# A change to a kernel

A Trainium2 kernel in raw Bass. Each change is traced through the code before it is run; then its result is given, and at the end why.

## The inputs

From the reference program:

~~~python
kernel_name = 'mk_seq_preln_d1_jaxref_r4_3d0f44'
_drawn_inputs = setup_inputs
def setup_inputs(seed: int=0):
    np.random.seed(seed)
    _w = jnp.asarray
    def _L0_attn_setup():
        import jax, jax.numpy as jnp
        import numpy as np
        HIDDEN = 1024
        NUM_HEADS = 32
        HEAD_DIM = HIDDEN // NUM_HEADS
        def _fp8_roundtrip(x):
            return x.astype(jnp.float8_e4m3fn).astype(jnp.float32)
        key = jax.random.key(seed)
        ks = jax.random.split(key, 10)
        B, S = (2, 1024)
        hidden_states = jax.random.normal(ks[0], (B, S, HIDDEN), dtype=jnp.float32)
        scale = 0.02
        def lin(kw, kb):
            w = jax.random.normal(kw, (HIDDEN, HIDDEN), dtype=jnp.float32) * scale
            b = jax.random.normal(kb, (HIDDEN,), dtype=jnp.float32) * scale
            return (w, b)
        wq, bq = lin(ks[1], ks[2])
        wk, bk = lin(ks[3], ks[4])
        wv, bv = lin(ks[5], ks[6])
        wl, bl = lin(ks[7], ks[8])
        wq, bq = (_fp8_roundtrip(wq), _fp8_roundtrip(bq))
        wk, bk = (_fp8_roundtrip(wk), _fp8_roundtrip(bk))
        wv, bv = (_fp8_roundtrip(wv), _fp8_roundtrip(bv))
        return {'hidden_states': hidden_states, 'wq': wq, 'bq': bq, 'wk': wk, 'bk': bk, 'wv': wv, 'bv': bv, 'wl': wl, 'bl': bl}
    _L0_attn_in = _L0_attn_setup()
    def _L0_ffn_setup():
        import jax, jax.numpy as jnp
        import numpy as np
        B, S, D_IN, D_OUT = (2, 512, 1024, 1024)
        E, K, R = (8, 2, 16)
        SCALING = 32.0 / 16.0
        key = jax.random.key(seed)
        ks = jax.random.split(key, 6)
        x = jax.random.normal(ks[0], (B, S, D_IN), dtype=jnp.float32)
        gate_w = jax.random.normal(ks[1], (E, D_IN), dtype=jnp.float32) * 0.02
        base_w = jax.random.normal(ks[2], (D_OUT, D_IN), dtype=jnp.float32) * 0.02
        base_b = jax.random.normal(ks[3], (D_OUT,), dtype=jnp.float32) * 0.02
        lora_A = jax.random.normal(ks[4], (E, R, D_IN), dtype=jnp.float32) * 0.02
        lora_B = jax.random.normal(ks[5], (E, D_OUT, R), dtype=jnp.float32) * 0.02
        return {'x': x, 'gate_w': gate_w, 'base_w': base_w, 'base_b': base_b, 'lora_A': lora_A, 'lora_B': lora_B}
    _L0_ffn_in = _L0_ffn_setup()
    _d = {'L0_attn_hidden_states': _L0_attn_in['hidden_states'], 'L0_attn_wq': _L0_attn_in['wq'], 'L0_attn_bq': _L0_attn_in['bq'], 'L0_attn_wk': _L0_attn_in['wk'], 'L0_attn_bk': _L0_attn_in['bk'], 'L0_attn_wv': _L0_attn_in['wv'], 'L0_attn_bv': _L0_attn_in['bv'], 'L0_attn_wl': _L0_attn_in['wl'], 'L0_attn_bl': _L0_attn_in['bl'], 'L0_ffn_gate_w': _L0_ffn_in['gate_w'], 'L0_ffn_base_w': _L0_ffn_in['base_w'], 'L0_ffn_base_b': _L0_ffn_in['base_b'], 'L0_ffn_lora_A': _L0_ffn_in['lora_A'], 'L0_ffn_lora_B': _L0_ffn_in['lora_B']}
    _x0 = _d['L0_attn_hidden_states']
    _d['L0_attn_hidden_states'] = jax.random.normal(jax.random.fold_in(jax.random.key(seed), 1), (2, 2048, 1024), dtype=_x0.dtype)
    del _x0
    return _d
def setup_inputs(seed=0):
    import zlib
    import numpy as np
    out = dict(_drawn_inputs(seed))
    spreads = {}
    factors = {'L0_attn_bq': 31.796, 'L0_attn_bk': 25.72, 'L0_attn_bv': 8.0, 'L0_ffn_base_b': 3.589}
    for name, (base, spread) in spreads.items():
        noise = np.random.default_rng([zlib.crc32(name.encode()), seed]).standard_normal(out[name].shape)
        drawn = base * np.exp(spread * noise) if base else spread * noise
        out[name] = jnp.asarray(drawn.astype(out[name].dtype))
    for name, factor in factors.items():
        out[name] = (out[name] * factor).astype(out[name].dtype)
    return out
~~~

## The kernel

This version passes the check below. Parts that the changes do not touch are left out, as marked.

~~~python
from contextlib import ExitStack
import concourse.bass as bass
from concourse import mybir
P = 128
QD = 32
NQ = P // QD
HID = 1024
HEADS = 32
HD = HID // HEADS
assert HD == QD and HEADS == QD
KC = HID // P
HALF = 512
NB = HID // HALF
EXPERTS = 8
RANK = 16
ER = EXPERTS * RANK
AG = ER + EXPERTS
# ... lines 18 to 20 left out
W_SCALE_EXP = 14
SCORE_SCALE = 1.0 / float(HD) ** 0.5
ALU = mybir.AluOpType
ACT = mybir.ActivationFunctionType
AX = mybir.AxisListType
F32 = mybir.dt.float32
F16 = mybir.dt.float16
I32 = mybir.dt.int32
# ... lines 29 to 34 stand in the diff
        def sb(name, shape, dt=F32):
            return ctx.enter_context(nc.sbuf_tensor(name, shape, dt))
        def ps(name, shape, dt=F32):
# ... lines 38 to 45 stand in the diff
        bias = {g: sb(f"bias_{g}", [P, HID]) for g in GROUPS}
        ident = sb("ident", [P, P])
        expert_no = sb("expert_no", [P, EXPERTS])
# ... lines 49 to 55 stand in the diff
        w_clamped = sb("w_clamped", [P, NG])
        w_exp = sb("w_exp", [P, NG], I32)
        w_scale_bits = sb("w_scale_bits", [P, NG], I32)
        w_undo_bits = sb("w_undo_bits", [P, NG], I32)
        w_scale = w_scale_bits[:, :].bitcast(F32)
        w_undo = w_undo_bits[:, :].bitcast(F32)
        lora_scale0 = sb("lora_scale0", [P, 1])
        lora_scale = sb("lora_scale", [P, 1])
        block_diag_len = QD * P
        work = sb("work", [P, block_diag_len + 9 * HID])
        at = [0]
        def carve(n):
# ... lines 68 to 75 stand in the diff
        soft = carve(HID)
        pt = carve(HID)
        assert at[0] == KC * HID
        ld = carve(HID)
        xn = carve(HID)
# ... lines 81 to 89 stand in the diff
        turned3 = turned.rearrange("p (t c) -> p t c", t=QD)
        x_hi = sb("x_hi", [P, KC, P], F16)
        x_lo = sb("x_lo", [P, KC, P], F16)
        x2_hi = sb("x2_hi", [P, KC, P], F16)
        x2_lo = sb("x2_lo", [P, KC, P], F16)
        low = sb("low", [P, ER])
        low_t = sb("low_t", [P, P])
        stats = sb("stats", [P, 2, 2, 6])
# ... lines 98 to 104 left out
        logits = sb("logits", [P, EXPERTS])
# ... lines 106 to 109 left out
        e2 = sb("e2", [P, 1])
        e_sum = sb("e_sum", [P, 1])
        w1 = sb("w1", [P, 1])
        w2 = sb("w2", [P, 1])
        hot1 = sb("hot1", [P, EXPERTS])
        hot2 = sb("hot2", [P, EXPERTS])
        w_full = sb("w_full", [P, EXPERTS])
        acc = [ps(f"acc{i}", [P, HALF]) for i in range(3)]
# ... lines 118 to 124 stand in the diff
        consts_set = sem("consts_set")
        sum_chunk = sem("sum_chunk")
        max_part = sem("max_part")
        max_all = sem("max_all")
        scale_step = sem("scale_step")
        scale_ready = sem("scale_ready")
# ... lines 131 to 136 stand in the diff
        flag_ready = sem("flag_ready")
        w_lo_done = sem("w_lo_done")
        diag_zero = sem("diag_zero")
        lora_scaled = sem("lora_scaled")
        ld_loaded = sem("ld_loaded")
        res_loaded = sem("res_loaded")
        y_stored = sem("y_stored")
        mv1 = sem("mv1")
        var1 = sem("var1")
        root1 = sem("root1")
        rstd1 = sem("rstd1")
        xn1_ready = sem("xn1_ready")
# ... lines 149 to 151 left out
        k_acc = sem("k_acc")
        q_acc = sem("q_acc")
        v_acc = sem("v_acc")
        k_biased = sem("k_biased")
        q_biased = sem("q_biased")
        v_biased = sem("v_biased")
# ... lines 158 to 179 left out
        x2t_done = sem("x2t_done")
# ... lines 181 to 188 left out
        e_summed = sem("e_summed")
        w1_ready = sem("w1_ready")
        w2_ready = sem("w2_ready")
        hots_ready = sem("hots_ready")
        full_ready = sem("full_ready")
        low_ready = sem("low_ready")
        low_turned = sem("low_turned")
        lowt_ready = sem("lowt_ready")
# ... lines 197 to 202 stand in the diff
            return ap[bass.ds(t * P, P), :]
        def pipeline(eng, step, tail):
            step(0, prev=False, nxt=True)
            with eng.Fori(1, T - 1) as t:
                step(t, prev=True, nxt=True)
            step(T - 1, prev=True, nxt=False)
            tail(T)
# ... lines 210 to 229 stand in the diff
                sp.wait_ge(base_free, 2 * p + 4)
                sp.dma_start(rows(out, p), y).then_inc(y_stored, 16)
            def step(t, prev, nxt):
                if prev and nxt:
                    sp.wait_ge(xn1_ready, t + 1)
                    sp.dma_start(ld, rows(x, t + 1)).then_inc(ld_loaded, 16)
                if prev:
                    sp.wait_ge(x1_ready, t)
                    sp.dma_start(res, rows(x, t)).then_inc(res_loaded, 16)
                    store(t - 1)
            pipeline(sp, step, lambda t: store(t - 1))
            sp.wait_ge(y_stored, 16 * (T + 1))
        @block.gpsimd
        def _(pool):
            def root(t, i, mv_ready, var_ready, root_ready, rstd_ready):
                pool.wait_ge(mv_ready, t + 1)
                nc.gpsimd.tensor_tensor(var[:, i:i + 1], mv[:, i, 1:2], eps[:, :], ALU.add).then_inc(var_ready, 1)
                pool.wait_ge(var_ready, t + 1)
                nc.gpsimd.tensor_tensor(root_var[:, i:i + 1], var[:, i:i + 1], pow_half[:, :],
                                        ALU.pow).then_inc(root_ready, 1)
                pool.wait_ge(root_ready, t + 1)
                nc.gpsimd.tensor_tensor(rstd[:, i:i + 1], root_var[:, i:i + 1], x_scale[:, :],
                                        ALU.mult).then_inc(rstd_ready, 1)
            nc.gpsimd.memset(ident[:, :], 0.0).then_inc(ident_zero, 1)
            pool.wait_ge(ident_zero, 1)
            nc.gpsimd.affine_select(out=ident[:, :], in_=ident[:, :], compare_op=ALU.not_equal, fill=1.0, base=0,
                                    pattern=[[-1, P]], channel_multiplier=1).then_inc(consts_set, 1)
            for e in range(EXPERTS):
                nc.gpsimd.memset(expert_no[:, e:e + 1], float(e)).then_inc(consts_set, 1)
            nc.gpsimd.memset(eps[:, :], LN_EPS).then_inc(consts_set, 1)
            nc.gpsimd.memset(pow_half[:, :], -0.5).then_inc(consts_set, 1)
            nc.gpsimd.memset(x_scale[:, :], 2.0 ** X_SCALE_EXP).then_inc(consts_set, 1)
# ... lines 262 to 271 stand in the diff
            def base_bias(p):
# ... lines 273 to 284 stand in the diff
                    norm2(t - 1)
                pool.drain()
                pool.wait_ge(diag_zero, 1)
                pool.wait_ge(qt_ready, t + 1)
                if prev:
                    pool.wait_ge(ctx_acc, t)
                spread(qdiag_ready)
                if prev:
                    base_bias(t - 1)
                else:
                    pool.wait_ge(lo_flagged, 1)
                    nc.gpsimd.partition_all_reduce(lo_flag_all[:, :], lo_flag[:, :], P, RMAX).then_inc(lo_reduced, 1)
                pool.drain()
                pool.wait_ge(diag_zero, 1)
                pool.wait_ge(vt_ready, t + 1)
                pool.wait_ge(scored, t + 1)
                spread(vdiag_ready)
            def tail(t):
                norm2(t - 1)
                base_bias(t - 1)
# ... lines 305 to 318 stand in the diff
                    act.wait_ge(done, 2 * t + h + 1)
                    c = KC // 2
                    nc.scalar.copy(dst[:, h * c:(h + 1) * c, :],
# ... lines 322 to 334 stand in the diff
                nc.scalar.activation(e2[:, :], gap[:, :], ACT.Exp).then_inc(e2_ready, 1)
            def low_copy(p):
                act.wait_ge(low_turned, p + 1)
                nc.scalar.copy(low_t[:, :], low_ps[:, 0:P]).then_inc(lowt_ready, 1)
            def step(t, prev, nxt):
                act.wait_ge(qt_ready, t + 1)
# ... lines 341 to 346 stand in the diff
                if nxt:
                    act.wait_ge(v_acc, 2 * t + 2)
                    rows_hi(t + 1, x_hi, xt_done, xhi_ready)
                if prev:
                    low_copy(t - 1)
                act.wait_ge(shifted, t + 1)
                nc.scalar.activation(soft, soft, ACT.Exp, scale=SCORE_SCALE).then_inc(exped, 1)
                act.wait_ge(vt_ready, t + 1)
                act.wait_ge(scored, t + 1)
                spread(vdiag_ready)
            def tail(t):
                rows_hi(t - 1, x2_hi, x2t_done, x2hi_ready)
                gate_exp(t - 1)
                low_copy(t - 1)
            pipeline(act, step, tail)
        @block.vector
# ... lines 363 to 369 stand in the diff
                dve.wait_ge(max_all, j + 1)
                nc.vector.tensor_scalar(w_clamped[:, j:j + 1], w_max[:, j:j + 1], 2.0 ** -90, None,
                                        ALU.max).then_inc(scale_step, 1)
                dve.wait_ge(scale_step, 2 * j + 1)
                nc.vector.tensor_single_scalar(w_exp[:, j:j + 1], w_clamped[:, j:j + 1].bitcast(I32), 0x7F800000,
                                               ALU.bitwise_and).then_inc(scale_step, 1)
                dve.wait_ge(scale_step, 2 * j + 2)
                nc.vector.tensor_scalar(w_scale_bits[:, j:j + 1], w_exp[:, j:j + 1], -1.0,
                                        float((W_SCALE_EXP + 254) << 23), ALU.mult, ALU.add).then_inc(scale_ready, 1)
                nc.vector.tensor_scalar(w_undo_bits[:, j:j + 1], w_exp[:, j:j + 1],
# ... lines 380 to 417 stand in the diff
            def ln_stats(i, src, mean_ready):
                for h in range(2):
                    nc.vector.bn_stats(stats[:, i, h, :], src[:, h * HALF:(h + 1) * HALF])
                dve.drain()
                nc.vector.bn_aggr(mv[:, i, :], stats[:, i, :, :].rearrange("p a b -> p (a b)")).then_inc(mean_ready, 1)
            def normalise(t, i, src, rstd_ready, ready):
                dve.wait_ge(rstd_ready, t + 1)
                nc.vector.tensor_scalar(xn, src, mv[:, i, 0:1], rstd[:, i:i + 1], ALU.subtract,
                                        ALU.mult).then_inc(ready, 1)
            def rows_lo(t, dst, hi, hi_ready, ready):
                c = KC // 2
                for h in range(2):
                    dve.wait_ge(hi_ready, 2 * t + h + 1)
                    nc.vector.tensor_tensor(dst[:, h * c:(h + 1) * c, :],
                                            turn_ps[:, h * HALF:(h + 1) * HALF].rearrange("p (k n) -> p k n", k=c),
                                            hi[:, h * c:(h + 1) * c, :], ALU.subtract).then_inc(ready, 1)
            def add_bias(t, n, g, j, bank, acc_done, biased):
                dve.wait_ge(acc_done, 2 * t + n + 1)
                s = slice(n * HALF, (n + 1) * HALF)
                nc.vector.scalar_tensor_tensor(out=ev[:, s], in0=acc[bank][:, :], scalar=w_undo[:, j:j + 1],
                                               in1=bias[g][:, s], op0=ALU.mult, op1=ALU.add).then_inc(biased, 1)
            ev_heads = ev.rearrange("p (h d) -> p h d", h=HEADS)
            dve.wait_ge(ld_loaded, 16)
# ... lines 441 to 453 stand in the diff
                dve.wait_ge(best_ready, p + 1)
                nc.vector.tensor_tensor(gap[:, :], best[:, 1:2], best[:, 0:1], ALU.subtract).then_inc(gap_ready, 1)
                nc.vector.max_index(best_at[:, :], best[:, :], logits[:, :]).then_inc(best_found, 1)
                dve.wait_ge(best_found, p + 1)
                nc.vector.tensor_copy(best_no[:, :], best_at[:, :]).then_inc(no_ready, 1)
                dve.wait_ge(e2_ready, p + 1)
                nc.vector.tensor_scalar(e_sum[:, :], e2[:, :], 1.0, None, ALU.add).then_inc(e_summed, 1)
                dve.wait_ge(e_summed, p + 1)
                nc.vector.reciprocal(w1[:, :], e_sum[:, :]).then_inc(w1_ready, 1)
                dve.wait_ge(w1_ready, p + 1)
                nc.vector.tensor_tensor(w2[:, :], e2[:, :], w1[:, :], ALU.mult).then_inc(w2_ready, 1)
                dve.wait_ge(no_ready, p + 1)
                nc.vector.tensor_scalar(hot1[:, :], expert_no[:, :], best_no[:, 0:1], w1[:, 0:1], ALU.is_equal,
                                        ALU.mult).then_inc(hots_ready, 1)
                dve.wait_ge(w2_ready, p + 1)
                nc.vector.tensor_scalar(hot2[:, :], expert_no[:, :], best_no[:, 1:2], w2[:, 0:1], ALU.is_equal,
                                        ALU.mult).then_inc(hots_ready, 1)
                dve.wait_ge(hots_ready, 2 * p + 2)
                nc.vector.tensor_tensor(w_full[:, :], hot1[:, :], hot2[:, :], ALU.add).then_inc(full_ready, 1)
                dve.wait_ge(full_ready, p + 1)
                nc.vector.scalar_tensor_tensor(
                    out=low[:, :].rearrange("p (e r) -> p e r", e=EXPERTS),
                    in0=acc[0][:, 0:ER].rearrange("p (e r) -> p e r", e=EXPERTS), scalar=lora_scale[:, 0:1],
                    in1=w_full[:, :].unsqueeze(2).to_broadcast([P, EXPERTS, RANK]),
                    op0=ALU.mult, op1=ALU.mult).then_inc(low_ready, 1)
            def finish(p, n):
                s = slice(n * HALF, (n + 1) * HALF)
# ... lines 481 to 487 stand in the diff
                nc.vector.transpose(ev_heads, attn_ps[:, :].rearrange("p (t h) -> p h t", t=QD)
                                    ).then_inc(ctx_turned, 1)
                dve.wait_ge(ctx_turned, p + 1)
                dve.wait_ge(res_loaded, 16 * (p + 1))
                dve.wait_ge(base_free, 2 * p + 2)
                nc.vector.tensor_tensor(x1, ev, res, ALU.add).then_inc(x1_ready, 1)
                dve.wait_ge(x1_ready, p + 1)
            def norm2(p):
# ... lines 496 to 506 stand in the diff
                nc.vector.transpose(kt.rearrange("p (t h) -> p h t", t=QD), ev_heads).then_inc(kt_ready, 1)
                dve.wait_ge(kt_ready, t + 1)
# ... lines 509 to 519 stand in the diff
                nc.vector.transpose(turned.rearrange("p (t h) -> p h t", t=QD), ev_heads).then_inc(qt_ready, 1)
# ... lines 521 to 537 stand in the diff
                                    ev.rearrange("p (h d) -> p d h", h=HEADS)).then_inc(vt_ready, 1)
                dve.wait_ge(vt_ready, t + 1)
                if prev:
                    gating(t - 1)
                if nxt:
                    dve.wait_ge(v_acc, 2 * t + 2)
                    rows_lo(t + 1, x_lo, x_hi, xhi_ready, xlo_ready)
                if not prev:
                    flag_low_parts()
                dve.wait_ge(scored, t + 1)
                scores = attn_ps[:, :].rearrange("p (t c) -> p t c", t=QD)
                s3 = soft.rearrange("p (t c) -> p t c", t=QD)
                nc.vector.tensor_reduce(top[:, :], scores, AX.X, ALU.max).then_inc(top_ready, 1)
# ... lines 551 to 558 stand in the diff
                nc.vector.reciprocal(inv[:, :], den[:, :]).then_inc(inv_ready, 1)
# ... lines 560 to 565 stand in the diff
                nc.vector.transpose(pt, soft).then_inc(pt_ready, 1)
                if prev:
                    finish(t - 1, 1)
                else:
                    publish_flag()
                dve.wait_ge(pt_ready, t + 1)
            def tail(t):
                attention_end(t - 1)
                ln_stats(1, x1, mv2)
                norm2(t - 1)
                rows_lo(t - 1, x2_lo, x2_hi, x2hi_ready, x2lo_ready)
                gating(t - 1)
                dve.wait_ge(y_stored, 16 * t)
                finish(t - 1, 0)
                finish(t - 1, 1)
            pipeline(dve, step, tail)
        @block.tensor
        def _(pe):
            pe.wait_ge(consts_set, EXPERTS + 4)
            def turn_rows(t, xn_ready, done):
                pe.wait_ge(xn_ready, t + 1)
                for k in range(KC):
                    mm = nc.tensor.transpose(turn_ps[:, k * P:(k + 1) * P], xn[:, k * P:(k + 1) * P], ident[:, :])
                    if k % (KC // 2) == KC // 2 - 1:
                        mm.then_inc(done, 1)
            def attend_one(moving, i):
                return nc.tensor.matmul(attn_ps[:, i * QD:(i + 1) * QD], diag[:, i, :],
                                        moving[:, i * QD:(i + 1) * QD], start=True, stop=True)
            def project(t, g, n, bank, done, any_low, moving=None, first=0, attended=None):
                cols = slice(n * HALF, (n + 1) * HALF)
                dst = acc[bank][:, :]
                for k in range(KC):
                    nc.tensor.matmul(dst, x_hi[:, k, :], w_hi[g][:, k, cols], start=(k == 0), stop=False)
                    if moving is not None:
                        attend_one(moving, first + k)
                if any_low is None:
                    for k in range(KC):
                        nc.tensor.matmul(dst, x_hi[:, k, :], w_lo[g][:, k, cols], start=False, stop=False)
                else:
                    with pe.If(any_low > 0):
                        for k in range(KC):
                            nc.tensor.matmul(dst, x_hi[:, k, :], w_lo[g][:, k, cols], start=False, stop=False)
                for k in range(KC):
                    mm = nc.tensor.matmul(dst, x_lo[:, k, :], w_hi[g][:, k, cols], start=False, stop=(k == KC - 1))
                    if k == KC - 1:
                        mm.then_inc(done, 1)
                    if moving is not None:
# ... lines 613 to 618 stand in the diff
                dst = acc[0][:, 0:AG]
                for k in range(KC):
                    nc.tensor.matmul(dst, x2_hi[:, k, :], ag_hi[:, k, :], start=(k == 0), stop=False)
                    nc.tensor.matmul(dst, x2_hi[:, k, :], ag_lo[:, k, :], start=False, stop=False)
                    mm = nc.tensor.matmul(dst, x2_lo[:, k, :], ag_hi[:, k, :], start=False, stop=(k == KC - 1))
                mm.then_inc(ag_acc, 1)
            def turn_low(p):
                pe.wait_ge(low_ready, p + 1)
                nc.tensor.transpose(low_ps[:, 0:P], low[:, :], ident[:, :]).then_inc(low_turned, 1)
            def dense(n, moving=None, tokens=range(0)):
                cols = slice(n * HALF, (n + 1) * HALF)
                dst = acc[1 + n][:, :]
                parts = ((x2_hi, w_hi["base"]), (x2_hi, w_lo["base"]), (x2_lo, w_hi["base"]))
# ... lines 632 to 639 left out
            def dense_lora(p):
                pe.wait_ge(lowt_ready, p + 1)
                for n in range(NB):
                    nc.tensor.matmul(acc[1 + n][:, :], low_t[:, :], lora_up[:, n * HALF:(n + 1) * HALF],
                                     start=False, stop=True).then_inc(base_acc, 1)
            def context_ready(p):
                pe.wait_ge(vdiag_ready, NQ * (p + 1))
                pe.wait_ge(pt_ready, p + 1)
            turn_rows(0, xn1_ready, xt_done)
            any_low = [None]
            def step(t, prev, nxt):
# ... lines 651 to 657 stand in the diff
                if prev:
                    pe.wait_ge(base_free, 2 * t - 1)
                    context_ready(t - 1)
                project(t, "k", 1, 1, k_acc, any_low[0], moving=pt if prev else None)
# ... lines 662 to 679 stand in the diff
                if nxt:
                    if prev:
                        pe.wait_ge(x2lo_ready, 2 * t)
                    turn_rows(t + 1, xn1_ready, xt_done)
                pe.wait_ge(kt_ready, t + 1)
                pe.wait_ge(qdiag_ready, NQ * (t + 1))
                if prev:
                    pe.wait_ge(ctx_turned, t)
                    pe.wait_ge(v_biased, 2 * t + 1)
                    dense(0, kt, range(3 * KC))
                    turn_low(t - 1)
                    pe.wait_ge(v_biased, 2 * t + 2)
                    dense(1, kt, range(3 * KC, QD))
                    dense_lora(t - 1)
                else:
# ... lines 695 to 700 stand in the diff
                context_ready(t - 1)
                for i in range(QD):
                    small = attend_one(pt, i)
                small.then_inc(ctx_acc, 1)
                turn_rows(t - 1, xn2_ready, x2t_done)
                pe.wait_ge(low_ready, t - 1)
                experts(t - 1)
# ... lines 708 to 713 left out
def kernel(**inputs):
# ... lines 715 to 720 left out
    B, S, D = x.shape
    arrays = {
# ... lines 723 to 725 left out
        "agT_dram": np.concatenate([get("L0_ffn_lora_A").reshape(ER, D).T, get("L0_ffn_gate_w").T], axis=1),
        "lora_b_dram": get("L0_ffn_lora_B").transpose(0, 2, 1).reshape(ER, D),
# ... lines 728 to 731 left out
    args = [nc.dram_tensor(n, a.shape, mybir.dt.from_np(a.dtype), kind="ExternalInput").ap()
# ... lines 733 to 737 left out
~~~

## The check

Each version is built for the chip and then run in the instruction-level simulator with its race detector on. The run must end, and the outputs must be finite and agree with the reference within bounds. A version can fail by a data race, a semaphore race, a deadlock, NaN or inf, wrong values, a read of memory that it has not written, or a refusal by the build. The simulator fills memory that was never written with NaN and refuses most reads of bytes that still belong to an earlier tile.

## Change 1, to the kernel above

~~~diff
--- before.py
+++ after.py
@@ -29,6 +29,8 @@
 U32 = mybir.dt.uint32
 RMAX = bass.bass_isa.ReduceOp.max
 GROUPS = ("k", "q", "v", "base")
+MATRICES = ("k", "ag", "q", "v", "base")
+K_, AG_, Q_, V_, BASE_ = range(len(MATRICES))
 def block_kernel(nc, x, wT, agT, lora_b, biases, out):
     T = x.shape[0] // P
     with ExitStack() as ctx:
@@ -38,8 +40,12 @@
             return ctx.enter_context(nc.psum_tensor(name, shape, dt))
         def sem(name):
             return ctx.enter_context(nc.semaphore(name))
-        w_hi = {g: sb(f"w_hi_{g}", [P, KC, HID], F16) for g in GROUPS}
-        w_lo = {g: sb(f"w_lo_{g}", [P, KC, HID], F16) for g in GROUPS}
+        w_hi = {g: sb(f"w_hi_{g}", [P, KC, HID], F16) for g in ("k", "q")}
+        w_lo = {g: sb(f"w_lo_{g}", [P, KC, HID], F16) for g in ("k", "q")}
+        v_parts = sb("v_parts", [P, 2, KC, HID], F16)
+        base_parts = sb("base_parts", [P, KC, 2, HID], F16)
+        w_hi["v"], w_lo["v"] = v_parts[:, 0, :, :], v_parts[:, 1, :, :]
+        w_hi["base"], w_lo["base"] = base_parts[:, :, 0, :], base_parts[:, :, 1, :]
         ag_hi = sb("ag_hi", [P, KC, AG], F16)
         ag_lo = sb("ag_lo", [P, KC, AG], F16)
         lora_up = sb("lora_up", [P, HID])
@@ -49,7 +55,7 @@
         eps = sb("eps", [P, 1])
         pow_half = sb("pow_half", [P, 1])
         x_scale = sb("x_scale", [P, 1])
-        NG = len(GROUPS) + 1
+        NG = len(MATRICES)
         w_chunk_sum = sb("w_chunk_sum", [P, NG, KC])
         w_part_max = sb("w_part_max", [P, NG])
         w_max = sb("w_max", [P, NG])
@@ -68,8 +74,6 @@
             at[0] += n
             return work[:, at[0] - n:at[0]]
         stage = work[:, 0:KC * HID].rearrange("p (k n) -> p k n", k=KC)
-        ag_stage = work[:, 0:KC * AG].rearrange("p (k n) -> p k n", k=KC)
-        AG_CHUNKS = -(-KC * AG // HID)
         diag = carve(block_diag_len).rearrange("p (t c) -> p t c", t=QD)
         res = carve(HID)
         x1 = carve(HID)
@@ -81,9 +85,21 @@
         ev = carve(HID)
         kt = carve(HID)
         turned = carve(HID)
+        ag_stage = work[:, at[0] - 2 * HID:at[0] - 2 * HID + KC * AG].rearrange("p (k n) -> p k n", k=KC)
+        assert KC * AG <= 2 * HID
+        q_stage = v_parts[:, :, :, :].rearrange("p a k n -> p (a k n)").bitcast(F32).rearrange(
+            "p (k n) -> p k n", k=KC)
+        base_slots = base_parts[:, :, :, :].rearrange("p k a n -> p (k a n)").bitcast(F32).rearrange(
+            "p (k n) -> p k n", k=KC)
+        HK = KC // 2
+        staged = {"k": [stage[:, k, :] for k in range(KC)],
+                  "ag": [ag_stage[:, k, :] for k in range(KC)],
+                  "q": [q_stage[:, k, :] for k in range(KC)],
+                  "v": [stage[:, k, :] for k in range(KC)],
+                  "base": [base_slots[:, HK + k, :] if k < HK else stage[:, k, :] for k in range(KC)]}
+        order = {g: [*range(KC)] if g in ("ag", "base") else [*range(HK, KC), *range(HK)] for g in MATRICES}
         y = kt
-        lo_bits = sb("lo_bits", [P, 3])
-        lo_float = sb("lo_float", [P, 1])
+        lo_top = sb("lo_top", [P, 1])
         lo_flag = sb("lo_flag", [P, 1])
         lo_flag_all = sb("lo_flag_all", [P, 1])
         lo_flag_int = sb("lo_flag_int", [P, 1], I32)
@@ -118,7 +134,7 @@
         turn_ps = ps("turn_ps", [P, HID])
         attn_ps = ps("attn_ps", [P, HID])
         low_ps = ps("low_ps", [P, HALF])
-        w_loaded = [sem(f"w_loaded{k}") for k in range(KC)]
+        w_loaded = {g: [sem(f"w_{g}_loaded{k}") for k in range(KC)] for g in GROUPS}
         ag_loaded = sem("ag_loaded")
         const_loaded = sem("const_loaded")
         ident_zero = sem("ident_zero")
@@ -131,6 +147,7 @@
         undo_ready = sem("undo_ready")
         w_hi_act = sem("w_hi_act")
         w_hi_dve = sem("w_hi_dve")
+        lo_squared = sem("lo_squared")
         lo_step = sem("lo_step")
         lo_flagged = sem("lo_flagged")
         lo_reduced = sem("lo_reduced")
@@ -197,6 +214,7 @@
         base_acc = sem("base_acc")
         base_free = sem("base_free")
         block = ctx.enter_context(nc.Block())
+        ACT_QUADRANTS, POOL_QUADRANTS = (0, 1, 2), (3,)
         ACT_HI = 5
         n_split = NG * KC
         def rows(ap, t):
@@ -210,20 +228,24 @@
         @block.sync
         def _(sp):
             sp.dma_start(ld, rows(x, 0)).then_inc(ld_loaded, 16)
-            for j in range(len(GROUPS)):
-                for k in range(KC):
-                    if j:
-                        sp.wait_ge(w_lo_done, (j - 1) * KC + k + 1)
-                    sp.dma_start(stage[:, k, :], wT[j, k * P:(k + 1) * P, :]).then_inc(w_loaded[k], 16)
-                if j == 0:
-                    for b, g in enumerate(GROUPS):
-                        sp.dma_start(bias[g][:, :], biases[b:b + 1, :].to_broadcast([P, HID])).then_inc(
-                            const_loaded, 16)
-                    sp.dma_start(lora_up[:, :], lora_b).then_inc(const_loaded, 16)
-                    sp.wait_ge(xn1_ready, 1)
-                    sp.dma_start(ld, rows(x, 1)).then_inc(ld_loaded, 16)
-            sp.wait_ge(w_lo_done, (len(GROUPS) - 1) * KC + AG_CHUNKS)
+            def load(g):
+                src = wT[GROUPS.index(g)]
+                for k in order[g]:
+                    if g == "v":
+                        sp.wait_ge(w_lo_done, order["k"].index(k) + 1)
+                    elif g == "base" and k >= HK:
+                        sp.wait_ge(w_lo_done, V_ * KC + order["v"].index(k) + 1)
+                    sp.dma_start(staged[g][k], src[k * P:(k + 1) * P, :]).then_inc(w_loaded[g][k], 16)
+            load("k")
             sp.dma_start(ag_stage, agT.rearrange("(k p) n -> p k n", p=P)).then_inc(ag_loaded, 16)
+            load("q")
+            for b, g in enumerate(GROUPS):
+                sp.dma_start(bias[g][:, :], biases[b:b + 1, :].to_broadcast([P, HID])).then_inc(const_loaded, 16)
+            sp.dma_start(lora_up[:, :], lora_b).then_inc(const_loaded, 16)
+            sp.wait_ge(xn1_ready, 1)
+            sp.dma_start(ld, rows(x, 1)).then_inc(ld_loaded, 16)
+            load("v")
+            load("base")
             sp.wait_ge(w_lo_done, n_split)
             sp.dma_start(res, rows(x, 0)).then_inc(res_loaded, 16)
             def store(p):
@@ -262,10 +284,14 @@
             pool.wait_ge(consts_set, EXPERTS + 4)
             root(0, 0, mv1, var1, root1, rstd1)
             for j in range(NG):
+                if j == BASE_:
+                    pool.wait_ge(xn1_ready, 1)
+                    root(1, 0, mv1, var1, root1, rstd1)
+                    pool.wait_ge(w_lo_done, BASE_ * KC)
+                    nc.gpsimd.memset(diag, 0.0).then_inc(diag_zero, 1)
+                    pool.drain()
                 pool.wait_ge(max_part, j + 1)
                 nc.gpsimd.partition_all_reduce(w_max[:, j:j + 1], w_part_max[:, j:j + 1], P, RMAX).then_inc(max_all, 1)
-            pool.wait_ge(w_lo_done, n_split)
-            nc.gpsimd.memset(diag, 0.0).then_inc(diag_zero, 1)
             pool.wait_ge(const_loaded, 16 * (len(GROUPS) + 1))
             def norm2(p):
                 root(p, 1, mv2, var2, root2, rstd2)
@@ -273,12 +299,12 @@
                 pool.wait_ge(xn2_ready, p + 1)
                 nc.gpsimd.tensor_tensor(x1, x1, bias["base"][:, :], ALU.add).then_inc(x1_biased, 1)
             def spread(ready):
-                for g in (2, 3):
+                for g in POOL_QUADRANTS:
                     s = slice(g * QD, (g + 1) * QD)
                     nc.gpsimd.tensor_copy(diag[s, :, s], turned3[s, :, :]).then_inc(ready, 1)
                     pool.drain()
             def step(t, prev, nxt):
-                if nxt:
+                if prev and nxt:
                     pool.wait_ge(xn1_ready, t + 1)
                     root(t + 1, 0, mv1, var1, root1, rstd1)
                 if prev:
@@ -305,14 +331,26 @@
             pipeline(pool, step, tail)
         @block.scalar
         def _(act):
-            def prepare(j, staged, hi, loaded, count):
-                for k in range(KC):
-                    act.wait_ge(loaded[k], count)
-                    nc.scalar.activation(hi[:, k, :], staged[:, k, :], ACT.Abs,
+            magnitudes = [part[:, :, :].rearrange("p k n -> p (k n)") for part in (x2_hi, x2_lo)]
+            def sums(g):
+                j = MATRICES.index(g)
+                for i, k in enumerate(order[g]):
+                    if g == "ag":
+                        act.wait_ge(ag_loaded, 16)
+                    else:
+                        act.wait_ge(w_loaded[g][k], 16)
+                    n = j * KC + i
+                    if n >= 2:
+                        act.wait_ge(sum_chunk, n - 1)
+                    nc.scalar.activation(magnitudes[n % 2][:, 0:staged[g][k].shape[-1]], staged[g][k], ACT.Abs,
                                          accum_out=w_chunk_sum[:, j, k:k + 1]).then_inc(sum_chunk, 1)
+            def high_parts(g, hi):
+                j = MATRICES.index(g)
                 act.wait_ge(scale_ready, j + 1)
-                for k in range(ACT_HI):
-                    nc.scalar.activation(hi[:, k, :], staged[:, k, :], ACT.Copy,
+                for k in order[g][:ACT_HI]:
+                    if g == "base" and k >= HK:
+                        act.wait_ge(w_lo_done, BASE_ * KC + k - HK + 1)
+                    nc.scalar.activation(hi[:, k, :], staged[g][k], ACT.Copy,
                                          scale=w_scale[:, j:j + 1]).then_inc(w_hi_act, 1)
             def rows_hi(t, dst, done, ready):
                 for h in range(2):
@@ -322,13 +360,14 @@
                                    turn_ps[:, h * HALF:(h + 1) * HALF].rearrange("p (k n) -> p k n", k=c)
                                    ).then_inc(ready, 1)
             def spread(ready):
-                for g in (0, 1):
+                for g in ACT_QUADRANTS:
                     s = slice(g * QD, (g + 1) * QD)
                     nc.scalar.copy(diag[s, :, s], turned3[s, :, :]).then_inc(ready, 1)
             rows_hi(0, x_hi, xt_done, xhi_ready)
-            for j, g in enumerate(GROUPS):
-                prepare(j, stage, w_hi[g], w_loaded, 16 * (j + 1))
-            prepare(NG - 1, ag_stage, ag_hi, [ag_loaded] * KC, 16)
+            for g in ("k", "ag", "q", "v"):
+                sums(g)
+                high_parts(g, ag_hi if g == "ag" else w_hi[g])
+            sums("base")
             act.wait_ge(diag_zero, 1)
             def gate_exp(p):
                 act.wait_ge(gap_ready, p + 1)
@@ -341,6 +380,8 @@
                 if prev:
                     act.wait_ge(ctx_acc, t)
                 spread(qdiag_ready)
+                if not prev:
+                    high_parts("base", w_hi["base"])
                 if prev:
                     rows_hi(t - 1, x2_hi, x2t_done, x2hi_ready)
                     gate_exp(t - 1)
@@ -363,7 +404,8 @@
         def _(dve):
             nc.vector.memset(low[:, :], 0.0).then_inc(base_free, 2)
             nc.vector.memset(logits[:, :], 0.0).then_inc(y_stored, 16)
-            def prepare(j, staged, hi, lo):
+            def prepare(g, hi, lo):
+                j = MATRICES.index(g)
                 dve.wait_ge(sum_chunk, KC * (j + 1))
                 nc.vector.tensor_reduce(w_part_max[:, j:j + 1], w_chunk_sum[:, j, :], AX.X,
                                         ALU.max).then_inc(max_part, 1)
@@ -380,38 +422,33 @@
                                         float((W_SCALE_EXP + X_SCALE_EXP) << 23), None, ALU.subtract
                                         ).then_inc(undo_ready, 1)
                 dve.wait_ge(scale_ready, j + 1)
-                for k in range(ACT_HI, KC):
-                    nc.vector.tensor_scalar(hi[:, k, :], staged[:, k, :], w_scale[:, j:j + 1], None,
-                                            ALU.mult).then_inc(w_hi_dve, 1)
-                for k in range(KC):
-                    if k < ACT_HI:
-                        dve.wait_ge(w_hi_act, j * ACT_HI + k + 1)
+                if g == "v":
+                    dve.wait_ge(w_lo_done, V_ * KC)
+                for i, k in enumerate(order[g]):
+                    if g == "base" and k >= HK:
+                        dve.wait_ge(w_lo_done, BASE_ * KC + k - HK + 1)
+                    if i < ACT_HI:
+                        dve.wait_ge(w_hi_act, j * ACT_HI + i + 1)
                     else:
-                        dve.wait_ge(w_hi_dve, j * (KC - ACT_HI) + k - ACT_HI + 1)
-                    nc.vector.scalar_tensor_tensor(out=lo[:, k, :], in0=staged[:, k, :],
+                        nc.vector.tensor_scalar(hi[:, k, :], staged[g][k], w_scale[:, j:j + 1], None,
+                                                ALU.mult).then_inc(w_hi_dve, 1)
+                        dve.wait_ge(w_hi_dve, j * (KC - ACT_HI) + i - ACT_HI + 1)
+                    nc.vector.scalar_tensor_tensor(out=lo[:, k, :], in0=staged[g][k],
                                                    scalar=w_scale[:, j:j + 1], in1=hi[:, k, :], op0=ALU.mult,
                                                    op1=ALU.subtract).then_inc(w_lo_done, 1)
-            def prepare_group(g):
-                j = GROUPS.index(g)
-                prepare(j, stage, w_hi[g], w_lo[g])
-            def prepare_experts():
-                prepare(NG - 1, ag_stage, ag_hi, ag_lo)
-                dve.wait_ge(undo_ready, NG)
-                nc.vector.tensor_tensor(lora_scale0[:, :], w_undo[:, NG - 1:NG], w_scale[:, NG - 2:NG - 1],
+            def lora_scaling():
+                nc.vector.tensor_tensor(lora_scale0[:, :], w_undo[:, AG_:AG_ + 1], w_scale[:, BASE_:BASE_ + 1],
                                         ALU.mult).then_inc(lora_scaled, 1)
                 dve.wait_ge(lora_scaled, 1)
                 nc.vector.tensor_scalar(lora_scale[:, :], lora_scale0[:, :], 2.0 ** X_SCALE_EXP * LORA_SCALING,
                                         None, ALU.mult).then_inc(lora_scaled, 1)
                 dve.wait_ge(lora_scaled, 2)
             def flag_low_parts():
-                for j, g in enumerate(("k", "q", "v")):
-                    nc.vector.tensor_reduce(lo_bits[:, j:j + 1],
-                                            w_lo[g][:, :, :].rearrange("p k n -> p (k n)").bitcast(I32), AX.X,
-                                            ALU.max, apply_absolute_value=True).then_inc(lo_step, 1)
-                dve.wait_ge(lo_step, 3)
-                nc.vector.tensor_reduce(lo_float[:, :], lo_bits[:, :], AX.X, ALU.max).then_inc(lo_step, 1)
-                dve.wait_ge(lo_step, 4)
-                nc.vector.tensor_scalar(lo_flag[:, :], lo_float[:, :], 0.0, None, ALU.not_equal).then_inc(lo_flagged, 1)
+                dve.wait_ge(lo_squared, 1)
+                nc.vector.tensor_reduce(lo_top[:, :], low_ps[:, 0:P], AX.X, ALU.max,
+                                        apply_absolute_value=True).then_inc(lo_step, 1)
+                dve.wait_ge(lo_step, 1)
+                nc.vector.tensor_scalar(lo_flag[:, :], lo_top[:, :], 0.0, None, ALU.not_equal).then_inc(lo_flagged, 1)
             def publish_flag():
                 dve.wait_ge(lo_reduced, 1)
                 nc.vector.tensor_copy(lo_flag_int[:, :], lo_flag_all[:, :]).then_inc(flag_ready, 1)
@@ -441,13 +478,14 @@
             ln_stats(0, ld, mv1)
             normalise(0, 0, ld, rstd1, xn1_ready)
             rows_lo(0, x_lo, x_hi, xhi_ready, xlo_ready)
-            prepare_group("k")
-            prepare_group("q")
+            prepare("k", w_hi["k"], w_lo["k"])
+            prepare("ag", ag_hi, ag_lo)
+            prepare("q", w_hi["q"], w_lo["q"])
             dve.wait_ge(const_loaded, 16 * (len(GROUPS) + 1))
             dve.wait_ge(consts_set, EXPERTS + 4)
             def gating(p):
                 dve.wait_ge(ag_acc, p + 1)
-                nc.vector.tensor_scalar(logits[:, :], acc[0][:, ER:AG], w_undo[:, NG - 1:NG], None,
+                nc.vector.tensor_scalar(logits[:, :], acc[0][:, ER:AG], w_undo[:, AG_:AG_ + 1], None,
                                         ALU.mult)
                 dve.drain()
                 nc.vector.max(best[:, :], logits[:, :]).then_inc(best_ready, 1)
@@ -481,7 +519,7 @@
                 if n == 0:
                     dve.wait_ge(x1_biased, p + 1)
                 dve.wait_ge(base_acc, 2 * p + n + 1)
-                nc.vector.scalar_tensor_tensor(out=y[:, s], in0=acc[1 + n][:, :], scalar=w_undo[:, NG - 2:NG - 1],
+                nc.vector.scalar_tensor_tensor(out=y[:, s], in0=acc[1 + n][:, :], scalar=w_undo[:, BASE_:BASE_ + 1],
                                                in1=x1[:, s], op0=ALU.mult, op1=ALU.add).then_inc(base_free, 1)
             def attention_end(p):
                 dve.wait_ge(ctx_acc, p + 1)
@@ -496,11 +534,11 @@
                 dve.wait_ge(xt_done, 2 * p + 2)
                 normalise(p, 1, x1, rstd2, xn2_ready)
             def step(t, prev, nxt):
-                add_bias(t, 0, "k", 0, 0, k_acc, k_biased)
+                add_bias(t, 0, "k", K_, 0, k_acc, k_biased)
                 if nxt:
                     dve.wait_ge(ld_loaded, 16 * (t + 2))
                     ln_stats(0, ld, mv1)
-                add_bias(t, 1, "k", 0, 1, k_acc, k_biased)
+                add_bias(t, 1, "k", K_, 1, k_acc, k_biased)
                 dve.wait_ge(k_biased, 2 * t + 2)
                 if prev:
                     dve.wait_ge(y_stored, 16 * t)
@@ -509,11 +547,11 @@
                 if prev:
                     attention_end(t - 1)
                 else:
-                    prepare_group("v")
-                add_bias(t, 0, "q", 1, 2, q_acc, q_biased)
+                    prepare("v", w_hi["v"], w_lo["v"])
+                add_bias(t, 0, "q", Q_, 2, q_acc, q_biased)
                 if prev:
                     ln_stats(1, x1, mv2)
-                add_bias(t, 1, "q", 1, 0, q_acc, q_biased)
+                add_bias(t, 1, "q", Q_, 0, q_acc, q_biased)
                 dve.wait_ge(q_biased, 2 * t + 2)
                 if prev:
                     dve.wait_ge(vdiag_ready, NQ * t)
@@ -521,17 +559,18 @@
                 if prev:
                     norm2(t - 1)
                 else:
-                    prepare_group("base")
-                    prepare_experts()
+                    normalise(1, 0, ld, rstd1, xn1_ready)
+                    prepare("base", w_hi["base"], w_lo["base"])
+                    dve.wait_ge(undo_ready, NG)
+                    lora_scaling()
                 dve.wait_ge(qt_ready, t + 1)
-                add_bias(t, 0, "v", 2, 1, v_acc, v_biased)
+                add_bias(t, 0, "v", V_, 1, v_acc, v_biased)
                 if prev:
                     rows_lo(t - 1, x2_lo, x2_hi, x2hi_ready, x2lo_ready)
-                if nxt:
-                    if prev:
-                        dve.wait_ge(x2t_done, 2 * t)
+                if prev and nxt:
+                    dve.wait_ge(x2t_done, 2 * t)
                     normalise(t + 1, 0, ld, rstd1, xn1_ready)
-                add_bias(t, 1, "v", 2, 2, v_acc, v_biased)
+                add_bias(t, 1, "v", V_, 2, v_acc, v_biased)
                 dve.wait_ge(v_biased, 2 * t + 2)
                 dve.wait_ge(qdiag_ready, NQ * (t + 1))
                 nc.vector.transpose(turned.rearrange("p (t d) -> p d t", t=QD),
@@ -551,8 +590,6 @@
                 dve.wait_ge(top_ready, t + 1)
                 nc.vector.tensor_tensor(s3, scores, top[:, :].unsqueeze(2).to_broadcast([P, QD, QD]),
                                         ALU.subtract).then_inc(shifted, 1)
-                if prev:
-                    finish(t - 1, 0)
                 dve.wait_ge(exped, t + 1)
                 nc.vector.tensor_reduce(den[:, :], s3, AX.X, ALU.add).then_inc(den_ready, 1)
                 dve.wait_ge(den_ready, t + 1)
@@ -560,6 +597,8 @@
                 dve.wait_ge(inv_ready, t + 1)
                 nc.vector.tensor_tensor(s3, s3, inv[:, :].unsqueeze(2).to_broadcast([P, QD, QD]),
                                         ALU.mult).then_inc(prob_ready, 1)
+                if prev:
+                    finish(t - 1, 0)
                 dve.wait_ge(prob_ready, t + 1)
                 if prev:
                     dve.wait_ge(ctx_acc, t)
@@ -613,6 +652,14 @@
                         small = attend_one(moving, first + KC + k)
                 if attended is not None:
                     small.then_inc(attended, 1)
+            def square_low_parts(g):
+                for k in range(KC):
+                    for c in range(HID // P):
+                        part = w_lo[g][:, k, c * P:(c + 1) * P]
+                        mm = nc.tensor.matmul(low_ps[:, 0:P], part, part, start=(g == "k" and k == 0 and c == 0),
+                                              stop=(g == "v" and k == KC - 1 and c == HID // P - 1))
+                if g == "v":
+                    mm.then_inc(lo_squared, 1)
             def experts(p):
                 pe.wait_ge(x2hi_ready, 2 * p + 2)
                 pe.wait_ge(x2lo_ready, 2 * p + 2)
@@ -651,7 +698,7 @@
                 pe.wait_ge(xhi_ready, 2 * t + 2)
                 pe.wait_ge(xlo_ready, 2 * t + 2)
                 if not prev:
-                    pe.wait_ge(w_lo_done, KC)
+                    pe.wait_ge(w_lo_done, (K_ + 1) * KC)
                 else:
                     pe.wait_ge(q_biased, 2 * t)
                 project(t, "k", 0, 0, k_acc, any_low[0])
@@ -662,18 +709,23 @@
                 if prev:
                     pe.wait_ge(base_free, 2 * t)
                 else:
-                    pe.wait_ge(w_lo_done, 2 * KC)
+                    pe.wait_ge(w_lo_done, (Q_ + 1) * KC)
                 project(t, "q", 0, 2, q_acc, any_low[0], moving=pt if prev else None, first=2 * KC,
                         attended=ctx_acc if prev else None)
                 pe.wait_ge(k_biased, 2 * t + 2)
                 project(t, "q", 1, 0, q_acc, any_low[0])
                 if not prev:
-                    pe.wait_ge(w_lo_done, 3 * KC)
+                    square_low_parts("k")
+                    square_low_parts("q")
+                if not prev:
+                    pe.wait_ge(w_lo_done, (V_ + 1) * KC)
                 project(t, "v", 0, 1, v_acc, any_low[0])
                 if prev:
                     turn_rows(t - 1, xn2_ready, x2t_done)
                 pe.wait_ge(q_biased, 2 * t + 1)
                 project(t, "v", 1, 2, v_acc, any_low[0])
+                if not prev:
+                    square_low_parts("v")
                 if prev:
                     pe.wait_ge(q_biased, 2 * t + 2)
                     experts(t - 1)
@@ -695,6 +747,7 @@
                     for i in range(QD):
                         small = attend_one(kt, i)
                     small.then_inc(scored, 1)
+                    pe.wait_ge(w_lo_done, n_split)
                     pe.wait_ge(flag_ready, 1)
                     any_low[0] = pe.value_load(lo_flag_int[0:1, 0:1], min_val=0, max_val=1)
             def tail(t):
~~~

### Trace

1. Hunks in order.
- Names: `MATRICES` = k, ag, q, v, base, indices 0 to 4.
- v and base weights become halves of `v_parts` and `base_parts`.
- `ag_stage` moves to the end of `work`. `q_stage` lies over `v_parts`, `base_slots` over `base_parts`. `staged` and `order` are new.
- `lo_bits` and `lo_float` become `lo_top`. `w_loaded` goes from 8 to 32 semaphores, and `lo_squared` is added.
- SP: new load order and waits.
- Pool: `root(1, ...)` and the `diag` memset move inside the loop; one spread quadrant instead of two.
- ACT: `prepare` splits into `sums` (scratch in `x2_hi`, `x2_lo`) and `high_parts`; three quadrants.
- DVE: new `prepare`, a flag read from `low_ps`, `normalise(1)` placed earlier, `finish(t - 1, 0)` later.
- PE: new `w_lo_done` thresholds, `square_low_parts`, and a wait for `n_split`.

2. Map of `work` in fp32 columns: diag 0-4095, res 4096, x1 5120, soft 6144, pt 7168, ld 8192, xn 9216, ev 10240, kt 11264, turned 12288, end 13312. `ag_stage` starts at 13312-2048 = 11264 and has 1088 columns, so it covers kt and 64 columns of turned. Stage chunks 0-3 are diag and 4-7 are res, x1, soft, pt. The weight halves keep their total bytes, so SBUF does not grow.

3. Is ag data overwritten early? kt is first written by the step 0 transpose, after `prepare("ag", ...)` on DVE. ACT's ag reads are covered there: DVE waited `sum_chunk` 16 and `w_hi_act` up to 10. DVE's own reads precede its write on its strict FIFO, with the `ln_stats` drain between. SP's only write to this area precedes them through `ag_loaded`. No conflict.

4. `load("v")`: order 4,5,6,7,0,1,2,3. Chunk 4 waits `w_lo_done` 1, chunk 0 waits 5, chunk 3 waits 8. The k order is the same, so each wait names the k chunk that leaves that slot. A lo instruction follows the hi part of its chunk, and sums precede the scale, so all readers are done.

5. `load("base")`: chunks 0-3 go to base slots 4-7, never used before. Chunk 4 goes to stage 4 after `w_lo_done` 25, chunk 7 after 28. v indices 0-3 are chunks 4-7, giving counts 25-28. These match.

6. q raw data lies over v's parts. ACT's `high_parts("v", ...)` writes hi chunk 4, which is in q raw chunk 2, after only `scale_ready` 4. Can DVE's q lo still be reading? DVE's path from `prepare("q")` to `prepare("v")` passes `ln_stats(0, ld, mv1)` in step 0, which contains `dve.drain()`. The v scale instruction is after that drain, so `scale_ready` 4 implies all q reads ended. ACT's own q reads are also covered by `w_hi_act` waits inside q's lo loop. DVE's own v writes have `dve.wait_ge(w_lo_done, V_ * KC)`, 24. The drain closes the ACT side.

7. Base raw chunk 0 is in slot 4. ACT takes k=0..4; for k=4 it waits `w_lo_done` 33. DVE i=0 waits `w_hi_act` 21 and its lo gives 33. Then i=4 waits 33 and `w_hi_act` 25. i=5 waits 34, when raw chunk 1 in slot 5 is spent; i=7 waits 36. No cycle, and no live slot is overwritten. `w_hi_dve` for base i=5..7 waits 13, 14, 15, matching three increments per matrix.

8. Scratch: for n>=2 the wait is `sum_chunk` n-1, the completion of chunk n-2, the last user of that half. Counts run 1..40. Both scratch tensors get their real data in step 1. ACT has by then passed `scale_ready` 5, which needs `sum_chunk` 40, and DVE waited 40 itself. ag slices have 136 columns on both sides. All eight `w_chunk_sum` columns are written for each j, although in another order.

9. Startup deadlock?
- ACT runs k, ag, q, v, `sums("base")`, then waits `diag_zero`.
- Pool at j=4 needs `xn1_ready` 1, `mv1` 2 (DVE step 0, before prepare v) and `w_lo_done` 32. The last needs max_all 4, which Pool has already issued at j=3.
- DVE reaches `mv1` 2 through `ld_loaded` 32; SP issues that load before `load("v")`.
- PE k needs `w_lo_done` 8, q needs 24, v needs 32. DVE waits for k_acc before prepare v and for q_acc only after it.
- DVE `prepare("base", ...)` needs ACT's base highs, which need `qt_ready` 1. The transpose with `qt_ready` is printed before the `if prev: norm2` branch, so it is already issued.
The chain advances.

10. Is the `diag` memset safe? `w_lo_done` 32 means v chunks 0-3 are read; base uses only stages 4-7. ACT waits `diag_zero`; Pool drains and waits before `spread`. ACT quadrants 0,1,2 plus Pool 3 give 4 increments = `NQ`. While base is prepared, spreads touch only diag. soft and pt are first written on DVE after `prepare("base", ...)`, and the res load waits `n_split` = 40.

11. `root(1, ...)` rewrites rstd after `xn1_ready` 1, when normalise(0) has ended. `normalise(1)` waits rstd1 2 and overwrites xn. PE's turn_rows(0) is finished, since DVE's rows_lo(0) followed `xhi_ready`, which followed `xt_done`. Pool's loop uses `prev and nxt`, so root(2) is next at t=1 after `xn1_ready` 2: no gap or repeat. DVE does the same: t=1 normalises row 2, a middle t makes t+1, and T-1 makes none.

12. Flag: PE issues 64 matmuls for each of k, q and v into `low_ps[:, 0:P]`, start only on k's first. They follow `w_lo_done` 24 and 32. low_ps has its own bank; the banks sum 3+2+2+1 = 8, so other groups do not clear its bits. Operands are fp16 in SBUF, [128,128], legal. Diagonal entries sum squares of every column, so zero means no low part; the smallest subnormal square, 2^-48, survives in fp32. DVE waits `lo_squared` 1 before reading; the next PE write to this bank waits `low_ready`, later on DVE. `lo_step` 1 and `lo_flagged` 1 match their single increments. Pool reduces, DVE publishes, and PE then waits `flag_ready`. PE's new `n_split` wait follows only DVE work already reachable.

13. `finish(t - 1, 0)` now follows the probability multiply. PE step t+1 waits `base_free` 2t+1 before bank 1; the initial 2 plus one gives 3 at t=1, matching. Nothing between the old and new place waits on that increment: exp uses `shifted`, and PE's lora waits `lowt_ready`, issued by ACT before its exp wait. Writing y=kt is after `scored`. `finish(t - 1, 1)` still comes later, so store's 2p+4 is met.

14. Indices: `w_undo` and `w_scale` are addressed as K_, Q_, V_, AG_ and BASE_ in every changed use. `lora_scaling` follows `undo_ready` 5 and `scale_ready` 5. w_hi and w_lo for v and base are APs, sliced like `stage[:, k, :]`. 25 semaphores are added; the printed list plus left-out lines stays below the 256 on the core, of which some are reserved.

15. Weighing: no fault was followed to a failure. The riskiest access is ACT writing v high parts over q's raw chunks; `dve.drain()` in `ln_stats`, between `prepare("q", ...)` and v's `scale_ready`, closes it. Remaining doubt lies in the left-out lines and the builder's view of the rearranged bitcasts. The forecast is a pass.

Verdict before the run: it passes the check (chance of passing: 86 in 100).

### Result

The version passed the check.

## Why change 1 passed

A near version failed with a semaphore race:

~~~text
SemaphoreRace: Activation (I-285) waits for semaphore $104 w_loaded4 >= 16, which can be met by SP (I-53) (incremented it to 16) and also by SP (I-62) (incremented it to 32): on hardware the wait may pass after either.
~~~

From that version to this one:

~~~diff
--- before.py
+++ after.py
@@ -135,5 +135,5 @@
         attn_ps = ps("attn_ps", [P, HID])
         low_ps = ps("low_ps", [P, HALF])
-        w_loaded = [sem(f"w_loaded{k}") for k in range(KC)]
+        w_loaded = {g: [sem(f"w_{g}_loaded{k}") for k in range(KC)] for g in GROUPS}
         ag_loaded = sem("ag_loaded")
         const_loaded = sem("const_loaded")
@@ -236,5 +236,5 @@
                     elif g == "base" and k >= HK:
                         sp.wait_ge(w_lo_done, V_ * KC + order["v"].index(k) + 1)
-                    sp.dma_start(staged[g][k], src[k * P:(k + 1) * P, :]).then_inc(w_loaded[k], 16)
+                    sp.dma_start(staged[g][k], src[k * P:(k + 1) * P, :]).then_inc(w_loaded[g][k], 16)
             load("k")
             sp.dma_start(ag_stage, agT.rearrange("(k p) n -> p k n", p=P)).then_inc(ag_loaded, 16)
@@ -286,4 +286,6 @@
             for j in range(NG):
                 if j == BASE_:
+                    pool.wait_ge(xn1_ready, 1)
+                    root(1, 0, mv1, var1, root1, rstd1)
                     pool.wait_ge(w_lo_done, BASE_ * KC)
                     nc.gpsimd.memset(diag, 0.0).then_inc(diag_zero, 1)
@@ -303,5 +305,5 @@
                     pool.drain()
             def step(t, prev, nxt):
-                if nxt:
+                if prev and nxt:
                     pool.wait_ge(xn1_ready, t + 1)
                     root(t + 1, 0, mv1, var1, root1, rstd1)
@@ -337,5 +339,5 @@
                         act.wait_ge(ag_loaded, 16)
                     else:
-                        act.wait_ge(w_loaded[k], 16 * (GROUPS.index(g) + 1))
+                        act.wait_ge(w_loaded[g][k], 16)
                     n = j * KC + i
                     if n >= 2:
~~~

The change lets SP run ahead. `load("k")` fills `stage` and `load("q")` fills `q_stage`, so no `wait_ge` stands between them and both loads of a chunk can be in flight together. The passing kernel reused `stage` and issued `sp.wait_ge(w_lo_done, (j - 1) * KC + k + 1)` before each reload; that kept a shared `w_loaded[k]` safe there.

The near version kept `w_loaded[k]` while dropping that order. Its message says that Activation I-285, waiting for `w_loaded4 >= 16`, can be met by SP I-53 (to 16) or SP I-62 (to 32). These are the k and q loads of chunk 4, the first two DMAs on SP that raise `w_loaded4`. The ids agree if numbering is consecutive: the other seven k loads and one `ag` load lie between them.

The rule behind the message: a wait must not be satisfiable by an increment it does not count, unless that increment is ordered after the wait or after the increments that the wait counts. Here the q load's increment is ordered after neither. The Trainium skill's page on DMA bandwidth and descriptors gives the chip side: a DMA's 16 is made up of separate engine completions, so two DMAs in flight on one semaphore can reach 16 before the first has fully landed. `sums("k")` could then read a partly loaded chunk.

Here `.then_inc(w_loaded[g][k], 16)` and `act.wait_ge(w_loaded[g][k], 16)` use a semaphore per matrix and chunk, each raised once, so only one load can meet each wait. The diff's Pool lines concern a different hazard, which the message does not report: with `root(1, ...)` left in `step`, Pool would wait for `max_part` 5 before it, while DVE's `normalise(1, ...)` waits for its result before `prepare("base", ...)` can raise `max_part` to 5.

The trace in hindsight. The forecast was right. The trace missed the main risk, though: step 1 notes that `w_loaded` grows from 8 to 32 semaphores, but no later step asks why, and step 15 names the overlay of v parts on q's raw chunks instead. Step 6's count holds: v hi chunk 4 begins 8192 bytes in, at q raw chunk 2, and the `drain` in `ln_stats` lies between. Step 14's 24 + 1 = 25 added semaphores is right, but its total leans on left-out lines. The pass settles the doubts in step 15 about the rearranged bitcasts and the builder, in the build and simulator only.

To carry over. When a change gives successive DMA loads separate buffers and drops the wait between them, check whether they still share a completion semaphore; if both can be in flight, a wait for the first one's count can be met by the second.
